# A change to a kernel

A Trainium2 kernel in raw Bass. Each change is traced through the code before it is run; then its result is given, and at the end why.

## The inputs

From the reference program:

~~~python
kernel_name = 'mk_gnn_resnorm_d4_gnn_r8_10d1a4'
~~~

The reference program's inputs, by name, type and shape:

~~~text
x: float32 [1250, 512]
src: int32 [21250]
dst: int32 [21250]
edge_attr_512: float32 [21250, 512]
L0_gnn_W1: float32 [512, 512]
L0_gnn_b1: float32 [512]
L0_gnn_W2: float32 [512, 512]
L0_gnn_b2: float32 [512]
L1_gnn_W1: float32 [512, 256]
L1_gnn_b1: float32 [256]
L1_gnn_W2: float32 [256, 512]
L1_gnn_b2: float32 [512]
L2_gnn_W: float32 [512, 512]
L2_gnn_b: float32 [512]
L3_gnn_W1: float32 [512, 512]
L3_gnn_b1: float32 [512]
L3_gnn_W2: float32 [512, 512]
L3_gnn_b2: float32 [512]
L3_gnn_gamma: float32 [512]
L3_gnn_beta: float32 [512]
~~~

## The kernel

This version passes the check below. Parts that the changes do not touch are left out, as marked.

~~~python
from contextlib import ExitStack
import concourse.bass as bass
from concourse import mybir
F32 = mybir.dt.float32
F32R = mybir.dt.float32r
BF16 = mybir.dt.bfloat16
F16 = mybir.dt.float16
I32 = mybir.dt.int32
ALU = mybir.AluOpType
ACT = mybir.ActivationFunctionType
AX = mybir.AxisListType
P = 128
N = 1250
D = 512
DH = 256
E = 21250
KC = D // P
NT = (N + P - 1) // P
TAIL = N - (NT - 1) * P
TPG = 4
GE = P * TPG
NG = (E + GE - 1) // GE
LAST = E - (NG - 1) * GE
LAST_P, LAST_R = divmod(LAST - P * 2, 2)
W = 38
NCODE = NT * W
CH = 418
CS = CH - 2
NCH = 3
CUTS = [(0, CH), (CH, 2 * CS + 2), (2 * CS + 2, N)]
BLOCK_SPAN = 7
BE = 256
NB = GE // BE
EW = 32
RING = 9
RING_C = 3
HOTS = 4
XRING = 3
ROWS_A = 32
Z_POOL, Z_DVE, Z_ACT = 2, 4, 8
FLAG_AT = 33
ACT_LOS = (2, 1, 2, 1)
NPAIR = NG // 2
LATE = 9
TURN_X = (18, 23)
GROUP_CUTS = (8, 16, 22, 28, 34, 38, NG)
GNODES, SLACK = 30, 24
NODE_CUTS = [0] + [GNODES * g - SLACK for g in GROUP_CUTS[:-1]] + [N]
NCUT = len(NODE_CUTS) - 1
SOON = 16
CMAX = max(b - a for a, b in zip(NODE_CUTS, NODE_CUTS[1:]))
XTILES = 4
TLAG = 3
BN_PARTS = ((0, 2 * P), (2 * P, 6 * P), (6 * P, N))
LN_SETS = ((0, 2), (2, 4), (4, 6), (6, 8), (8, 9), (9, 10))
PE_SUMS = (2, 3, 5, 6, 8, 9)
EPS = 1e-5
assert LAST_P == 1 and LAST_R == 0 and CS * (NCH - 1) + CH == N and NCODE <= 512 and NG == 2 + NT * HOTS and NG % 2 == 0 and NB * EW * 2 == P and not any(g % 2 for g in GROUP_CUTS)
assert BLOCK_SPAN * GE + 1 <= 4096 and BE < LAST < GE and (TPG * 2 + 3) * NG <= 512
def rows(j):
    return P if j < NT - 1 else TAIL
def gnn_kernel(nc, x, src, dst, edge_attr, w01, b01, w02, b02, w11, b11, w12, b12, w2, b2,
               w31, b31, w32, b32, gamma, beta, out, x3_dram):
    with ExitStack() as ctx:
        cursor = [(nc.sbuf_base + 31) // 32 * 32]
        def place(nbytes):
            at = cursor[0]
            cursor[0] += (nbytes + 31) // 32 * 32
            return at
        def at(name, shape, dtype, offset):
            return nc.alloc_sbuf_tensor_at(name, shape, dtype, offset=offset)
        def sb(name, shape, dtype):
            size = 2 if dtype in (BF16, F16) else 4
            n = 1
            for s in shape[1:]:
                n *= s
            return at(name, shape, dtype, place(n * size))
        def sem(name):
            return ctx.enter_context(nc.semaphore(name))
# ... lines 80 to 87 left out
        w2_s = sb("w2_s", [P, KC, D], F32)
        w01_s, w02_s = (at(n, [P, KC, D], F32, r_w + i * KC * D * 4) for i, n in enumerate(("w01_s", "w02_s")))
        w31_s, w32_s = (at(n, [P, KC, D], F32, r_w + i * KC * D * 4) for i, n in enumerate(("w31_s", "w32_s")))
        counts = at("counts", [P, NT, N], F32R, r_c)
        countsT = at("countsT", [P, NT, N], F32R, r_a)
        counts_x = at("counts_x", [P, NT, N], F32, r_c)
        countsT_x = at("countsT_x", [P, NT, N], F32, r_a)
        def f32(ap):
            return ap if ap.dtype == F32 else ap.bitcast(F32)
        def diagonal_of(c):
            main = c[:, :, :].rearrange("p j n -> p (j n)")[:, 0:(NT - 1) * (N + P)].rearrange("p (j r) -> p j r", r=N + P)[:, :, 0:P]
            return main, c[:, NT - 1, (NT - 1) * P:N]
        xT0 = at("xT0", [P, KC, N], F32, r_z)
        u_hi = at("u_hi", [P, NT, D], F32R, r_h)
# ... lines 102 to 148 left out
        def ea_slot(i):
            early = z2_lo_at // (TPG * D * 4)
            if early <= i < early + RING_C:
                return at(f"ea{i}", [P, TPG, D], F32, r_c + (XRING + i - early) * TPG * D * 4)
            return at(f"ea{i}", [P, TPG, D], F32, r_a + (i if i < early else i - RING_C) * TPG * D * 4)
# ... lines 154 to 162 left out
        cols = sb("cols", [P, 5, KC], F32)
# ... lines 164 to 169 left out
        hot_w = at("hot_w", [P, RING, TPG, EW], F32, w11_at)
        assert RING * TPG * EW <= 3 * D and w11_at + 4 * D * 4 <= w2_at
        zn = at("zn", [P, 2, D], F32, w2_at)
        h1 = at("h1", [P, KC, CMAX], F32, w2_at + 2 * D * 4)
        assert 2 * D + KC * CMAX <= KC * D
        base_i = sb("base_i", [1, 1 + NB, NG], I32)
# ... lines 176 to 190 left out
        degt = sb("degt", [P, 4, NT], F32)
        bn_st = sb("bn_st", [P, KC, NCUT, 6], F32)
        bn_mv = sb("bn_mv", [P, KC, 2], F32)
        bn_t = sb("bn_t", [P, 4, KC], F32)
        assert cursor[0] <= nc.sbuf_usable_end, cursor[0] - nc.sbuf_usable_end
        ps = ctx.enter_context(nc.psum_tensor("ps", [P, 8, 512], F32))
# ... lines 197 to 226 left out
        x3_copied = sem("x3_copied")
        pre_done, h1_ready, h2_done = sem("pre_done"), sem("h1_ready"), sem("h2_done")
        ea_loaded = [sem(f"ea_loaded{i}") for i in range(RING)]
        xg_loaded = [[sem(f"xg_loaded{i}_{r}") for r in range(TPG)] for i in range(XRING)]
# ... lines 231 to 237 left out
        w02_split, w2_split = sem("w02_split"), sem("w2_split")
        h1_hi0_ready, h1_f0_ready, z2_hi_ready = sem("h1_hi0_ready"), sem("h1_f0_ready"), sem("z2_hi_ready")
        h2_ready, bn_step, bn_sq, bn_ready = (
            sem("h2_ready"), sem("bn_step"), sem("bn_sq"), sem("bn_ready"))
        bn_calc, mv3_set = sem("bn_calc"), sem("mv3_set")
        std3_ready, rstd3_ready, nmr3_ready = sem("std3_ready"), sem("rstd3_ready"), sem("nmr3_ready")
        hn_dve, hn_act = sem("hn_dve"), sem("hn_act")
        def last_sum(j):
            return ps[0:rows(j), (j + 4) % 8, :] if j in PE_SUMS else xn[0:rows(j), j, :]
        out_stored = sem("out_stored")
        def node_rows(t):
            return t[0:(NT - 1) * P, :].rearrange("(j p) d -> p j d", p=P)
        def w_view(t):
            return t.rearrange("(k p) n -> p k n", p=P)
        def feature_cols(t):
            return t.rearrange("(c p) -> p c", p=P)
        def ea_rows(g):
            return edge_attr[g * GE:(g + 1) * GE, :].rearrange("(b p r) d -> p b (r d)", b=NB, r=2)
        def at_chunk(q):
            return GROUP_CUTS[q] + (1 if NCUT - 3 <= q < NCUT - 1 else 3)
        def pair_at(m):
            return 2 * m + (3 if m >= SOON else 4)
        def chunk_of(j):
            return (j * P + rows(j) - 1) // CS if j < NT - 1 else NCH - 1
        def act_lo(g):
            return range(TPG - ACT_LOS[g % HOTS], TPG)
        def tile_rows(g, r):
            return LAST_P if g == NG - 1 and r >= 2 else P
        def halves(i):
            return 2 * i, 2 * i + 1
        def chunk_ready(q):
            return 2 * GROUP_CUTS[q]
        def load_rows(queue, name, t):
            for a, b in ((0, ROWS_A), (ROWS_A, NG - 1)):
                queue.dma_start(row[name][a:b, :], t[a * GE:b * GE].rearrange("(g e) -> g e", e=GE)).then_inc(rows_loaded[name], 16)
            queue.dma_start(row[name][NG - 1:NG, 0:LAST], t[(NG - 1) * GE:E].rearrange("(a e) -> a e", a=1)).then_inc(rows_loaded[name], 16)
        block = ctx.enter_context(nc.Block())
        @block.sync
        def _(sp):
# ... lines 277 to 282 left out
            sp.dma_start(xn[0:TAIL, NT - 1, :], x[(NT - 1) * P:N, :]).then_inc(x_loaded[3], 16)
            sp.dma_start(cols[:, 0, :], feature_cols(b01), allow_slow_non_contiguous=True).then_inc(cols_loaded, 16)
            sp.dma_start(w02_s[:, :, :], w_view(w02)).then_inc(w02_loaded, 16)
            for t, b in ((b02_b, b02), (b11_b, b11), (b12_b, b12), (b2_b, b2)):
# ... lines 287 to 289 left out
            sp.dma_start(w2_s[:, :, :], w_view(w2)).then_inc(w2_loaded, 16)
            for i, b in enumerate((b31, b32, gamma, beta)):
                sp.dma_start(cols[:, 1 + i, :], feature_cols(b), allow_slow_non_contiguous=True).then_inc(cols_loaded, 16)
            sp.wait_ge(g_ready, NT)
            sp.dma_start(w31_s[:, :, :], w_view(w31)).then_inc(w3_loaded, 16)
            sp.dma_start(w32_s[:, :, :], w_view(w32)).then_inc(w3_loaded, 16)
            sp.wait_ge(agg_done[2], NCH * KC)
            def load(g):
                s = g % RING
                if g >= RING:
                    sp.wait_ge(scat_done, g - RING + 1)
                if g < NG - 1:
                    sp.dma_start(ea[s][:, :, :].rearrange("p (b r) d -> p b (r d)", b=NB), ea_rows(g)).then_inc(ea_loaded[s], 16)
                    return
                e0 = g * GE
                sp.dma_start(ea[s][:, 0:2, :].rearrange("p r d -> p (r d)"),
                             edge_attr[e0:e0 + BE, :].rearrange("(p r) d -> p (r d)", r=2)).then_inc(ea_loaded[s], 16)
                sp.dma_start(ea[s][0:LAST_P, 2:4, :].rearrange("p r d -> p (r d)"),
                             edge_attr[e0 + BE:e0 + BE + 2 * LAST_P, :].rearrange("(p r) d -> p (r d)", r=2)).then_inc(ea_loaded[s], 16)
# ... lines 309 to 342 left out
            def lo_hots(g):
                slot = g % HOTS
                if g >= HOTS:
                    pool.wait_ge(cnt_done, g - HOTS + 1)
                for r in range(act_lo(g)[0]):
                    ins = pool.tensor_scalar(hot_lo[:, slot, r, :], iota_n[:, 0:P], src_loT[:, r, g:g + 1], None, ALU.is_equal)
                ins.then_inc(lo_ready, 1)
# ... lines 350 to 376 left out
                def fix_load(g, r, attrs):
                    n = g * TPG + r
                    pool.tensor_copy(idx4[:, 0, 0:1], srcT_i[:, r:r + 1, bass.ds(g, 1)].rearrange("p a b -> p (a b)")).then_inc(fix_idx, 1)
                    pool.wait_ge(fix_idx, n + 1)
                    pool.sem_inc(idx_seen, 1)
                    pool.indirect_dma_start(out=xg[:, 0, 0, :], out_offset=None, in_=x3_dram[:, :],
                                            in_offset=bass.IndirectOffsetOnAxis(ap=idx4[:, 0, 0:1], axis=0)).then_inc(fix_x, 16)
                    pool.dma_start(xg[0:attrs.shape[0], 1, 0, :], attrs).then_inc(fix_e, 16)
                    pool.wait_ge(fix_added, n * KC + KC + 1)
# ... lines 386 to 393 left out
            def gather(g):
                slot = g % XRING
                for r in range(TPG if g < NG - 1 else 2):
                    if g >= XRING:
                        pool.wait_ge(add_done, TPG * (g - XRING) + r + 1)
                    pool.indirect_dma_start(out=xg[:, slot, r, :], out_offset=None, in_=x3_dram[:, :],
                                            in_offset=bass.IndirectOffsetOnAxis(ap=srcT_i[:, r, g:g + 1], axis=0)).then_inc(xg_loaded[slot][r], 16)
# ... lines 401 to 403 left out
        def _(act):
            def evac_T(n, j, dst_t):
                act.wait_ge(xT_done, n + 1)
                act.copy(dst_t[:, :, P * j:P * j + rows(j)],
                         ps[:, n % 2, :].rearrange("p (c n) -> p c n", c=KC)[:, :, 0:rows(j)]).then_inc(xT_evac, 1)
# ... lines 409 to 422 left out
            def act_hots(g):
                slot = g % HOTS
                if g >= HOTS:
                    act.wait_ge(cnt_done, g - HOTS + 1)
                for i, r in enumerate(act_lo(g)):
                    act.activation(hot_abs[:, slot, i, :], iota_n[:, 0:P], ACT.Abs, bias=src_loT[:, r, g:g + 1], scale=-1.0).then_inc(abs_ready, 1)
                for i, r in enumerate(act_lo(g)):
                    abs_made[0] += 1
                    act.wait_ge(abs_ready, abs_made[0])
                    ins = act.activation(hot_lo[:, slot, r, :], hot_abs[:, slot, i, :], ACT.Relu, bias=one_s[:, 0:1], scale=-1.0)
                ins.then_inc(act_lo_ready, 1)
            def evac_u(j):
                act.wait_ge(u_done, j + 1)
                act.copy(u_hi[0:rows(j), j, :], ps[0:rows(j), 2 + j % 2, :])
                act.copy(u_f[0:rows(j), j, :], ps[0:rows(j), 2 + j % 2, :]).then_inc(u_evac, 1)
# ... lines 438 to 448 left out
            def evac_agg(layer, nc_, emit):
                with act.Fori(0, NCH) as i:
                    for cc in range(nc_):
                        act.wait_ge(agg_done[layer], i * nc_ + cc + 1)
                        emit(cc, bass.ds(i * CS, CH))
# ... lines 454 to 456 left out
            act.wait_ge(cols_loaded, 80)
            evac_agg(0, KC, lambda cc, n: act.activation(h1_hi0[:, cc, n], ps[:, cc, 0:CH], ACT.Relu, bias=cols[:, 0, cc:cc + 1])
                     .then_inc(h1_hi0_ready, 1))
            act.wait_ge(w1_loaded, 32)
            act.copy(w11_hi[:, :, :], w11_s[:, :, :]).then_inc(w11_split, 1)
            def sqrt_var(n):
                act.wait_ge(ln_step, 2 * n + 2)
                act.activation(std[:, n % 2:n % 2 + 1], mv[:, n % 2, 1:2], ACT.Sqrt, bias=eps_s[:, 0:1]).then_inc(std_ready, 1)
            def copy_x1(j):
                act.wait_ge(xT_done, NT + j + 1)
                if j >= XTILES:
                    act.wait_ge(g_done, j - XTILES + 1)
                act.copy(x1_hi[:, j % XTILES, :, 0:rows(j)],
                         ps[:, 4 + j % 2, :].rearrange("p (c n) -> p c n", c=KC)[:, :, 0:rows(j)]).then_inc(x1_hi_ready, 1)
            def norm_and_turn(cT):
                for j in range(NT - 1):
                    sqrt_var(j)
                for t in range(3 * NT):
                    j, q = divmod(t, 3)
                    act.wait_ge(t_done, t + 1)
                    n0, n1 = 4 * P * q, min(4 * P * (q + 1), N)
                    act.copy(cT[0:rows(j), j, n0:n1], ps[0:rows(j), t % 4, 0:n1 - n0]).then_inc(t_evac, 1)
                    if t == 2:
                        sqrt_var(NT - 1)
                    if t in TURN_X:
                        copy_x1(TURN_X.index(t))
# ... lines 483 to 488 left out
            def relu_g(j):
                act.wait_ge(g_read, j + 1)
                act.activation(g_hi[0:rows(j), j, :], g_f[0:rows(j), j % 4, :], ACT.Relu)
                act.activation(g_f[0:rows(j), j % 4, :], g_f[0:rows(j), j % 4, :], ACT.Relu).then_inc(g_relu, 1)
            for j in range(len(TURN_X), NT):
                copy_x1(j)
# ... lines 495 to 504 left out
            def scale_x(j):
                act.wait_ge(x_ready, NT + j + 1)
                if j >= 2:
                    act.wait_ge(xs_ready, j - 1)
                if j == 0:
                    act.wait_ge(deg_ready, 1)
                act.activation(xs_f[0:rows(j), j % 2, :], xn[0:rows(j), j, :], ACT.Copy, scale=deg[0:rows(j), 1, j:j + 1])
                act.activation(xs_hi[0:rows(j), j, :], xn[0:rows(j), j, :], ACT.Copy, scale=deg[0:rows(j), 1, j:j + 1]).then_inc(xs_done, 1)
# ... lines 513 to 529 left out
            act.copy(hT[:, :, :], x3T[:, :, :]).then_inc(x3_copied, 1)
            def rectify(g):
                s = g % RING
                act.wait_ge(add_done, TPG * g + TPG)
                if g < NG - 1:
                    act.activation(ea[s][:, :, :], ea[s][:, :, :], ACT.Relu).then_inc(relu_done, 1)
                    return
                act.activation(ea[s][:, 0:2, :], ea[s][:, 0:2, :], ACT.Relu)
                act.activation(ea[s][0:LAST_P, 2:4, :], ea[s][0:LAST_P, 2:4, :], ACT.Relu).then_inc(relu_done, 1)
            def evac_pair(m):
                act.wait_ge(scat_done, 2 * m + 2)
                if m >= 2:
                    act.wait_ge(turn_done, m - 1)
                act.copy(zn[:, m % 2, :], ps[:, 4 + m % 2, :]).then_inc(zn_ready, 1)
            def hidden_chunk(q, f):
                n = NODE_CUTS[q + 1] - NODE_CUTS[q]
                act.wait_ge(pre_done, q * KC + f + 1)
                if q and f == 0:
                    act.wait_ge(h2_done, q * KC)
                act.activation(h1[:, f, 0:n], ps[:, 2 + f % 2, 0:n], ACT.Relu, bias=cols[:, 1, f:f + 1]).then_inc(h1_ready, 1)
            for g in range(NG + LATE):
                if g < NG:
                    rectify(g)
                if g % 2 == 0 and 2 <= g <= NG:
                    evac_pair(g // 2 - 1)
                for q in range(NCUT):
                    if g in (at_chunk(q) + 1, at_chunk(q) + 2):
                        for f in halves(g - at_chunk(q) - 1):
                            hidden_chunk(q, f)
            act.wait_ge(bn_step, 2 * KC)
            act.activation(bn_t[:, 0, :], bn_mv[:, :, 1:2].rearrange("p c a -> p (c a)"), ACT.Sqrt, bias=eps_s[:, 0:1]).then_inc(bn_sq, 1)
            act.wait_ge(bn_ready, 1)
            for n0, n1 in BN_PARTS:
                for cc in range(KC // 2, KC):
                    ins = act.activation(hT[:, cc, n0:n1], hT[:, cc, n0:n1], ACT.Identity, bias=bn_t[:, 3, cc:cc + 1], scale=bn_t[:, 2, cc:cc + 1])
                ins.then_inc(hn_act, 1)
            def normalise(i):
                act.wait_ge(nmr3_ready, i + 1)
                for j in range(*LN_SETS[i]):
                    act.activation(xn[0:rows(j), j, :], last_sum(j), ACT.Identity, bias=nmr3[0:rows(j), j:j + 1],
                                   scale=rstd3[0:rows(j), j:j + 1]).then_inc(x_ready, 1)
            for i, (a, b) in enumerate(LN_SETS):
                act.wait_ge(ln_step, 2 * (3 * NT + b))
                act.activation(std3[:, a:b], mv3[:, a:b, 1:2].rearrange("p j a -> p (j a)"), ACT.Sqrt, bias=eps_s[:, 0:1]).then_inc(std3_ready, 1)
                if i:
                    normalise(i - 1)
            normalise(len(LN_SETS) - 1)
        @block.vector
        def _(dve):
            steps = [0]
            def step(ins):
                steps[0] += 1
                ins.then_inc(prep, 1)
                dve.wait_ge(prep, steps[0])
            dve.memset(row["dst_i"][ROWS_A:NG, BE:GE], -1).then_inc(row_pad, 1)
            dve.memset(row["src_i"][ROWS_A:NG, BE:GE], 0).then_inc(row_pad, 1)
# ... lines 586 to 599 left out
            srcT = tabT[:, TPG:2 * TPG, :]
            step(dve.tensor_scalar(hiT_i[:, :, :], srcT_i[:, :, :], P.bit_length() - 1, None, ALU.logical_shift_right))
            dve.scalar_tensor_tensor(out=src_loT[:, :, :], in0=hiT_i[:, :, :], scalar=float(-P), in1=srcT,
                                     op0=ALU.mult, op1=ALU.add).then_inc(idx_ready, 1)
# ... lines 604 to 610 left out
            def counts_check(i):
                if i == 0:
                    dve.tensor_scalar(ltT[:, :, :], codeT[:, :, :], 1.0, None, ALU.is_ge).then_inc(checked, 1)
                if i == 1:
                    dve.wait_ge(checked, 1)
# ... lines 616 to 626 left out
                if i == 5:
                    dve.wait_ge(checked, 4)
                    dve.tensor_scalar(flag3[:, 2:3], flag3[:, 1:2], float(E), None, ALU.is_lt).then_inc(checked, 1)
                if i == 6:
                    dve.wait_ge(checked, 5)
# ... lines 632 to 636 left out
            def edge_windows():
                valid = valid_w[:, :, :]
                step(dve.tensor_tensor(relwT[:, :, :].rearrange("p (b r) g -> p b r g", b=NB), dstT.rearrange("p (b r) g -> p b r g", b=NB),
                                       base2_b.unsqueeze(2).to_broadcast([P, NB, 2, NG]), ALU.subtract))
                step(dve.tensor_scalar(valid, relwT[:, :, :], 0.0, None, ALU.is_ge))
                step(dve.scalar_tensor_tensor(out=valid, in0=relwT[:, :, :], scalar=float(EW), in1=valid, op0=ALU.is_lt, op1=ALU.mult))
                dve.tensor_reduce(bad_col[:, 1:2], valid.rearrange("p t g -> p (t g)"), AX.X, ALU.add).then_inc(bad_ready, 1)
            def order_check():
                lo_b, hi_b = (tabT[0:1, 2 * TPG + i, :] for i in (1, 2))
                cut1 = NG + NG - 1
                dve.tensor_tensor(gap[:, 0:NG], hi_b, lo_b, ALU.subtract)
                dve.tensor_tensor(gap[:, NG:cut1], lo_b[:, 1:NG], hi_b[:, 0:NG - 1], ALU.subtract)
                step(dve.tensor_tensor(gap[:, cut1:cut1 + NG // 2 - 1], lo_b[:, 2:NG:2],
                                       iota_n[0:1, 2 * GNODES - SLACK:GNODES * NG - SLACK:2 * GNODES], ALU.subtract))
                step(dve.tensor_reduce(flag3[:, 0:1], gap[:, :], AX.X, ALU.min))
            def join_flags():
                dve.wait_ge(bad_turned, 2)
                step(dve.tensor_reduce(flag3[:, 1:2], ps[0:1, 2, 0:P], AX.X, ALU.add))
                step(dve.tensor_scalar(flag3[:, 2:3], flag3[:, 1:2], float(E), None, ALU.is_lt))
                step(dve.scalar_tensor_tensor(out=flag3[:, 3:4], in0=flag3[:, 0:1], scalar=0.0, in1=flag3[:, 2:3],
                                              op0=ALU.is_lt, op1=ALU.max))
                dve.tensor_copy(flag_i[:, 1:2], flag3[:, 3:4]).then_inc(flag_ready, 1)
            dve.wait_ge(consts, 6)
            def code_hots(g):
                slot = g % HOTS
                if g >= HOTS:
                    dve.wait_ge(cnt_done, g - HOTS + 1)
                for r in range(TPG):
                    ins = dve.tensor_scalar(hot_code[:, slot, r, :], iota_c[:, :], codeT[:, r, g:g + 1], None, ALU.is_equal)
                ins.then_inc(hot_ready, 1)
            def add_counts(g):
                base = dve.value_load(base_i[0:1, 0, g:g + 1], min_val=0, max_val=N - W)
                if g + 2 < NG:
                    code_hots(g + 2)
                dve.wait_ge(cnt_done, g + 1)
                if g:
                    dve.wait_ge(cnt_added, g)
                win = counts[:, :, bass.ds(base, W)]
                dve.tensor_tensor(win, ps[:, 4 + g % HOTS, 0:NCODE].rearrange("p (h w) -> p h w", h=NT), f32(win), ALU.add).then_inc(cnt_added, 1)
            def low_u(j):
                dve.wait_ge(u_evac, j + 1)
                dve.tensor_tensor(u_lo[0:rows(j), j, :], u_f[0:rows(j), j, :], f32(u_hi[0:rows(j), j, :]),
                                  ALU.subtract).then_inc(u_ready, 1)
# ... lines 680 to 690 left out
            def diagonal(c, op, done):
                for d, i in zip(diagonal_of(c), (ident[:, :].unsqueeze(1).to_broadcast([P, NT - 1, P]), ident[:, 0:TAIL])):
                    dve.tensor_tensor(d, f32(d), i, op).then_inc(done, 1)
            def low_h0(c):
                for n in range(NCH * KC):
                    i, cc = divmod(n, KC)
                    nodes = slice(i * CS, i * CS + CH)
                    dve.wait_ge(h1_hi0_ready, n + 1)
                    dve.tensor_scalar(h1_f0[:, n % 2, :], ps[:, cc, 0:CH], cols[:, 0, cc:cc + 1], 0.0, ALU.add, ALU.max).then_inc(h1_f0_ready, 1)
                    dve.wait_ge(h1_f0_ready, n + 1)
                    dve.tensor_tensor(h1_lo0[:, cc, nodes], h1_f0[:, n % 2, :], h1_hi0[:, cc, nodes].bitcast(F32),
# ... lines 702 to 706 left out
            def in_degrees(c, cT):
                dve.tensor_reduce(deg[:, 2, 0:NT - 1], f32(cT[:, 0:NT - 1, :]), AX.X, ALU.add).then_inc(deg_step, 1)
                dve.tensor_reduce(deg[0:TAIL, 2, NT - 1:NT], f32(cT[0:TAIL, NT - 1, :]), AX.X, ALU.add).then_inc(deg_step, 1)
                diagonal(c, ALU.subtract, diag_taken)
# ... lines 711 to 714 left out
            with dve.If(irregular > 0):
# ... lines 716 to 718 left out
                with dve.Fori(0, TPG * NG) as t:
                    dve.tensor_scalar(fixc_dst[:, :], iota_n[:, :], ends[:, bass.ds(t, 1)], None, ALU.is_equal)
                    for h in range(NT):
                        dve.tensor_scalar(fixc_src[:, 0:rows(h)], iota_n[:, P * h:P * h + rows(h)],
                                          ends[:, bass.ds(t + TPG * NG, 1)], None, ALU.is_equal).then_inc(fixc_hot, 1)
                        dve.wait_ge(fixc_done, t * NT + h + 1)
                        for q, (n0, n1) in enumerate(CUTS):
# ... lines 726 to 736 left out
            def ln_begin(n, j, y_sum):
                dve.wait_ge(y_done, n + 1)
                y_sum(xn[0:rows(j), j, :], ps[0:rows(j), 4 + n % 2, :]).then_inc(y_read, 1)
                dve.wait_ge(y_read, n + 1)
                dve.bn_stats(stats[0:rows(j), n % 2, :], xn[0:rows(j), j, :]).then_inc(ln_step, 1)
                dve.wait_ge(ln_step, 2 * n + 1)
                dve.bn_aggr(mv[0:P if j < NT - 1 else TAIL, n % 2, :], stats[0:rows(j), n % 2, :]).then_inc(ln_step, 1)
            def ln_finish(n, j):
                dve.wait_ge(std_ready, n + 1)
                dve.reciprocal(rstd[0:rows(j), n % 2:n % 2 + 1], std[0:rows(j), n % 2:n % 2 + 1]).then_inc(rstd_ready, 1)
                dve.wait_ge(rstd_ready, n + 1)
                dve.tensor_scalar(xn[0:rows(j), j, :], xn[0:rows(j), j, :], mv[0:rows(j), n % 2, 0:1], rstd[0:rows(j), n % 2:n % 2 + 1],
                                  ALU.subtract, ALU.mult).then_inc(x_ready, 1)
            def layer_norm(layer, before, y_sum):
                for j in range(NT):
                    before(j)
                    ln_begin(NT * layer + j, j, y_sum(j))
                    if j:
                        ln_finish(NT * layer + j - 1, j - 1)
                ln_finish(NT * layer + NT - 1, NT - 1)
            def plus_x(j):
                return lambda xr, y: dve.tensor_tensor(xr, y, xr, ALU.add)
            layer_norm(0, lambda j: dve.wait_ge(xb_ready[0], j + 1), plus_x)
            edge_windows()
            order_check()
            def hidden_in(j):
                dve.wait_ge(x1_hi_ready, j + 1)
                dve.tensor_tensor(x1_lo[:, j % XTILES, :, 0:rows(j)], ps[:, 4 + j % 2, :].rearrange("p (c n) -> p c n", c=KC)[:, :, 0:rows(j)],
                                  x1_hi[:, j % XTILES, :, 0:rows(j)].bitcast(F32), ALU.subtract).then_inc(xT_evac, 1)
            def hidden_out(j):
                dve.wait_ge(g_done, j + 1)
                if j >= 4:
                    dve.wait_ge(g_ready, j - 3)
                dve.tensor_tensor(g_f[0:rows(j), j % 4, :], ps[0:rows(j), 6 + j % 2, 0:DH], b11_b[0:rows(j), :], ALU.add).then_inc(g_read, 1)
                dve.wait_ge(xT_done, NT + j + 1)
                dve.scalar_tensor_tensor(out=xn[0:rows(j), j, :], in0=b12_b[0:rows(j), :], scalar=deg[0:rows(j), 0, j:j + 1],
                                         in1=xn[0:rows(j), j, :], op0=ALU.mult, op1=ALU.add).then_inc(xb_ready[1], 1)
# ... lines 774 to 806 left out
            with dve.If(irregular > 0):
                with dve.Fori(0, NG) as g:
                    for rr in range(TPG):
                        n = g * TPG + rr
                        if rr == 0:
                            dve.wait_ge(fix_x, g * (16 * TPG) + 16)
                            dve.wait_ge(fix_e, g * (16 * TPG) + 16)
                        else:
                            dve.wait_ge(fix_x, g * (16 * TPG) + 16 * (rr + 1))
                            dve.wait_ge(fix_e, g * (16 * TPG) + 16 * (rr + 1))
                        dve.tensor_tensor(xg[:, 0, 0, :], xg[:, 0, 0, :], xg[:, 1, 0, :], ALU.add).then_inc(fix_msg, 1)
                        dve.wait_ge(fix_msg, n * 2 + 1)
                        dve.tensor_scalar(xg[:, 0, 0, :], xg[:, 0, 0, :], 0.0, None, ALU.max)
                        dve.tensor_scalar(fix_hot[:, :], iota_n[:, :],
                                          tabT[:, rr:rr + 1, bass.ds(g, 1)].rearrange("p a b -> p (a b)"), None,
                                          ALU.is_equal).then_inc(fix_msg, 1)
                        for cc in range(KC):
                            dve.wait_ge(fix_done, n * KC + cc + 1)
                            for q, (n0, n1) in enumerate(CUTS):
                                ins = dve.tensor_tensor(x3T[:, cc, n0:n1], ps[:, q, 0:n1 - n0], x3T[:, cc, n0:n1], ALU.add)
                            ins.then_inc(fix_added, 1)
                            dve.wait_ge(fix_added, n * KC + cc + 2)
                dve.memset(base_i[:, 1:1 + NB, :], N - EW).then_inc(win_cleared, 1)
                dve.memset(relwT[:, :, :], -1.0).then_inc(win_cleared, 1)
                dve.wait_ge(win_cleared, 2)
            dve.memset(mv3[:, :, :], 1.0).then_inc(mv3_set, 1)
            def add_rows(g):
                s, slot = g % RING, g % XRING
                dve.wait_ge(ea_loaded[s], 16 * (g // RING + 1) + 16 * (g == NG - 1))
                for r in range(TPG):
                    if g == NG - 1 and r >= 2:
                        dve.wait_ge(end_loaded[r - 2], 16)
                    else:
                        dve.wait_ge(xg_loaded[slot][r], 16 * (g // XRING + 1))
                    n = tile_rows(g, r)
                    dve.tensor_tensor(ea[s][0:n, r, :], ea[s][0:n, r, :], xg[0:n, slot, r, :], ALU.add).then_inc(add_done, 1)
                if g >= RING:
                    dve.wait_ge(scat_done, g - RING + 1)
                dve.tensor_tensor(hot_w[:, s, :, :], iota_n[:, 0:EW].unsqueeze(1).to_broadcast([P, TPG, EW]),
                                  relwT[:, :, g:g + 1].to_broadcast([P, TPG, EW]), ALU.is_equal).then_inc(win_ready, 1)
            def add_pair(m):
                bases = [dve.value_load(base_i[0:1, 1 + j % NB, 2 * m + j // NB:2 * m + j // NB + 1], min_val=0, max_val=N - EW)
                         for j in range(4)]
                dve.wait_ge(turn_done, m + 1)
                for j in range(4):
                    if m or j:
                        dve.wait_ge(win_added, 4 * m + j)
                    win = x3T[:, :, bass.ds(bases[j], EW)]
                    dve.tensor_tensor(win, win, ps[:, 6 + m % 2, :].rearrange("p (c w) -> p c w", c=KC)[:, :, EW * j:EW * j + EW],
                                      ALU.add).then_inc(win_added, 1)
            def add_chunk(q, cc):
                n0, n1 = NODE_CUTS[q], NODE_CUTS[q + 1]
                n = q * KC + cc
                dve.wait_ge(h2_done, n + 1)
                dve.scalar_tensor_tensor(out=hT[:, cc, n0:n1], in0=ps[:, cc % 2, 0:n1 - n0], scalar=cols[:, 2, cc:cc + 1],
                                         in1=hT[:, cc, n0:n1], op0=ALU.add, op1=ALU.add).then_inc(h2_ready, 1)
                dve.wait_ge(h2_ready, n + 1)
                ins = dve.bn_stats(bn_st[:, cc, q, :], hT[:, cc, n0:n1])
                if q == NCUT - 1:
                    ins.then_inc(bn_step, 1)
            for g in range(NG + LATE):
                if g < NG:
                    add_rows(g)
                for m in range(NPAIR):
                    if g == pair_at(m):
                        add_pair(m)
                for q in range(NCUT - 1):
                    if g in (at_chunk(q) + 5, at_chunk(q) + 7):
                        for cc in halves((g - at_chunk(q) - 5) // 2):
                            add_chunk(q, cc)
            for cc in range(KC):
                add_chunk(NCUT - 1, cc)
                dve.wait_ge(bn_step, 2 * cc + 1)
                dve.bn_aggr(bn_mv[:, cc, :], bn_st[:, cc, :, :].rearrange("p q s -> p (q s)")).then_inc(bn_step, 1)
            dve.wait_ge(bn_sq, 1)
            dve.reciprocal(bn_t[:, 1, :], bn_t[:, 0, :]).then_inc(bn_calc, 1)
            dve.wait_ge(bn_calc, 1)
            dve.tensor_tensor(bn_t[:, 2, :], bn_t[:, 1, :], cols[:, 3, :], ALU.mult).then_inc(bn_calc, 1)
            dve.wait_ge(bn_calc, 2)
            dve.tensor_tensor(bn_t[:, 1, :], bn_mv[:, :, 0:1].rearrange("p c a -> p (c a)"), bn_t[:, 2, :], ALU.mult).then_inc(bn_calc, 1)
            dve.wait_ge(bn_calc, 3)
            dve.tensor_tensor(bn_t[:, 3, :], cols[:, 4, :], bn_t[:, 1, :], ALU.subtract).then_inc(bn_ready, 1)
            dve.wait_ge(bn_ready, 1)
            dve.wait_ge(mv3_set, 1)
            def apply_bn(i):
                n0, n1 = BN_PARTS[i]
                for cc in range(KC // 2):
                    ins = dve.tensor_scalar(hT[:, cc, n0:n1], hT[:, cc, n0:n1], bn_t[:, 2, cc:cc + 1], bn_t[:, 3, cc:cc + 1], ALU.mult, ALU.add)
                ins.then_inc(hn_dve, 1)
            def last_stats(j):
                n = 3 * NT + j
                dve.wait_ge(y_done, n + 1)
                if j not in PE_SUMS:
                    dve.tensor_tensor(xn[0:rows(j), j, :], ps[0:rows(j), (j + 4) % 8, :], xn[0:rows(j), j, :], ALU.add).then_inc(y_read, 1)
                    dve.wait_ge(y_read, 3 * NT + sum(i not in PE_SUMS for i in range(j + 1)))
                dve.bn_stats(stats[0:rows(j), n % 2, :], last_sum(j)).then_inc(ln_step, 1)
                dve.wait_ge(ln_step, 2 * n + 1)
                dve.bn_aggr(mv3[0:rows(j), j, :], stats[0:rows(j), n % 2, :]).then_inc(ln_step, 1)
            def last_scale(i):
                a, b = LN_SETS[i]
                dve.wait_ge(std3_ready, i + 1)
                dve.reciprocal(rstd3[:, a:b], std3[:, a:b]).then_inc(rstd3_ready, 1)
                dve.wait_ge(rstd3_ready, i + 1)
                dve.scalar_tensor_tensor(out=nmr3[:, a:b], in0=mv3[:, a:b, 0:1].rearrange("p j a -> p (j a)"), scalar=-1.0, in1=rstd3[:, a:b],
                                         op0=ALU.mult, op1=ALU.mult).then_inc(nmr3_ready, 1)
            apply_bn(0)
            apply_bn(1)
            for i, (a, b) in enumerate(LN_SETS):
                for j in range(a, b):
                    last_stats(j)
                if i == 0:
                    apply_bn(2)
                else:
                    last_scale(i - 1)
            last_scale(len(LN_SETS) - 1)
        @block.tensor
        def _(pe):
            def transpose_x(n, j, src_t, ready, bank=0):
                ready(j)
                if n >= 2:
                    pe.wait_ge(xT_evac, n - 1)
                for cc in range(KC):
                    ins = pe.transpose(ps[:, bank + n % 2, P * cc:P * cc + rows(j)], src_t[0:rows(j), j, P * cc:P * cc + P],
                                       ident[0:rows(j), 0:rows(j)])
                ins.then_inc(xT_done, 1)
# ... lines 932 to 943 left out
            def turn_x(j):
                transpose_x(j, j, xn, lambda j: pe.wait_ge(x_loaded[j // 3], 16))
            turn_x(0)
            turn_x(1)
            def count_group(g):
                slot = g % HOTS
                pe.wait_ge(hot_ready, g + 1)
                pe.wait_ge(lo_ready, g + 1)
                pe.wait_ge(act_lo_ready, g + 1)
                if g >= HOTS:
                    pe.wait_ge(cnt_added, g - HOTS + 1)
                for r in range(TPG):
                    ins = pe.matmul(ps[:, 4 + slot, 0:NCODE], hot_lo[:, slot, r, :], hot_code[:, slot, r, :],
                                    start=(r == 0), stop=(r == TPG - 1))
                ins.then_inc(cnt_done, 1)
# ... lines 959 to 977 left out
            def general_counts():
                pe.sem_inc(fixc_added, 1)
                with pe.Fori(0, TPG * NG) as t:
                    for h in range(NT):
                        pe.wait_ge(fixc_hot, t * NT + h + 1)
                        pe.wait_ge(fixc_added, t * NT + h + 1)
                        for q, (n0, n1) in enumerate(CUTS):
                            ins = pe.matmul(ps[0:rows(h), 4 + q, 0:n1 - n0], fixc_src[:, 0:rows(h)], fixc_dst[:, n0:n1],
                                            start=True, stop=True)
                        ins.then_inc(fixc_done, 1)
            def aggregate(layer, blocks, parts, adj, ready):
                def products(parts, rhs, cc, n, first, last):
                    pairs = [(part, j) for j in range(NT) for part in parts]
                    for m, (part, j) in enumerate(pairs):
                        if cc == 0 and part is parts[0]:
                            pe.wait_ge(ready[0] if first else ready[1], j + 1)
                        ins = pe.matmul(ps[:, cc, 0:CH], part[0:rows(j), j, P * cc:P * cc + P], rhs[0:rows(j), j, n],
                                        start=(first and m == 0), stop=(last and m == len(pairs) - 1))
                    if last:
                        ins.then_inc(agg_done[layer], 1)
                def chunks(parts, rhs):
                    with pe.Fori(0, NCH) as i:
                        n = bass.ds(i * CS, CH)
                        for cc in range(blocks):
                            pe.wait_ge(agg_evac[layer], i * blocks + cc + 1)
                            products(parts if layer else parts[0:1], rhs, cc, n, True, layer > 0)
                        if layer == 0:
                            for cc in range(blocks):
                                products(parts[1:2], rhs, cc, n, False, True)
                chunks(parts, adj)
            def project(parts, kc, j, n):
                if n >= 2:
                    pe.wait_ge(y_read, n - 1)
                pairs = [(act_t, w, k) for act_t, w in parts for k in range(kc)]
                for m, (act_t, w, k) in enumerate(pairs):
                    ins = pe.matmul(ps[0:rows(j), 4 + n % 2, :], act_t[:, k, P * j:P * j + rows(j)], w[:, k, :],
                                    start=(m == 0), stop=(m == len(pairs) - 1))
                ins.then_inc(y_done, 1)
            def turn_x1(j):
                transpose_x(NT + j, j, xn, lambda j: pe.wait_ge(x_ready, j + 1), 4)
            def turn_counts(c):
                for t in range(3 * NT):
                    j, q = divmod(t, 3)
                    if t in TURN_X:
                        pe.wait_ge(y_read, NT)
                        turn_x1(TURN_X.index(t))
                    if t >= 4:
                        pe.wait_ge(t_evac, t - 3)
                    for i in range(4 * q, min(4 * q + 4, NT)):
                        ins = pe.transpose(ps[0:rows(j), t % 4, P * (i - 4 * q):P * (i - 4 * q) + rows(i)],
                                           f32(c[0:rows(i), i, P * j:P * j + rows(j)]), ident[0:rows(i), 0:rows(i)])
                    ins.then_inc(t_done, 1)
            def hidden(j):
                pe.wait_ge(xT_evac, NT + j + 1)
                if j >= 2:
                    pe.wait_ge(g_read, j - 1)
                pairs = [(t, w, k) for t, w in ((x1_hi, w11_hi), (x1_hi, w11_lo), (x1_lo, w11_hi)) for k in range(KC)]
                for m, (t, w, k) in enumerate(pairs):
                    ins = pe.matmul(ps[0:rows(j), 6 + j % 2, 0:DH], t[:, j % XTILES, k, 0:rows(j)], w[:, k, :],
                                    start=(m == 0), stop=(m == len(pairs) - 1))
                ins.then_inc(g_done, 1)
            def through_layers(regular):
                c, cT = (counts, countsT) if regular else (counts_x, countsT_x)
                def cut(*parts):
                    return [part if regular else part[:, :, :].bitcast(F32) for part in parts]
# ... lines 1043 to 1090 left out
            with pe.If(irregular > 0):
                pe.wait_ge(xT_evac, 3 * NT)
                pe.sem_inc(fix_added, 1)
                with pe.Fori(0, NG) as g:
                    for r in range(TPG):
                        n = g * TPG + r
                        pe.wait_ge(fix_msg, n * 2 + 2)
                        for cc in range(KC):
                            pe.wait_ge(fix_added, n * KC + cc + 1)
                            for q, (n0, n1) in enumerate(CUTS):
                                ins = pe.matmul(ps[:, q, 0:n1 - n0], xg[:, 0, 0, P * cc:P * cc + P], fix_hot[:, n0:n1],
                                                start=True, stop=True)
# ... lines 1103 to 1105 left out
            pe.wait_ge(w3_loaded, 32)
            def scatter(g):
                pe.wait_ge(relu_done, g + 1)
                pe.wait_ge(win_ready, g + 1)
                if g % 2 == 0 and g >= 4:
                    pe.wait_ge(zn_ready, g // 2 - 1)
                for r in range(2):
                    for b in range(NB):
                        at_w = EW * (g % 2 * NB + b)
                        ins = pe.matmul(ps[at_w:at_w + EW, 4 + g // 2 % 2, :], hot_w[:, g % RING, 2 * b + r, :], ea[g % RING][:, 2 * b + r, :],
                                        start=(r == 0), stop=(r == 1))
                ins.then_inc(scat_done, 1)
            def turn(m):
                pe.wait_ge(zn_ready, m + 1)
                if m >= 2:
                    pe.wait_ge(win_added, 4 * (m - 1))
                for cc in range(KC):
                    ins = pe.transpose(ps[:, 6 + m % 2, P * cc:P * cc + P], zn[:, m % 2, P * cc:P * cc + P], ident[:, :])
                ins.then_inc(turn_done, 1)
            def pre_chunk(q, f):
                n0, n1 = NODE_CUTS[q], NODE_CUTS[q + 1]
                if f == 0:
                    pe.wait_ge(win_added, chunk_ready(q))
                if q * KC + f >= 2:
                    pe.wait_ge(h1_ready, q * KC + f - 1)
                for k in range(KC):
                    ins = pe.matmul(ps[:, 2 + f % 2, 0:n1 - n0], w31_s[:, k, P * f:P * f + P], x3T[:, k, n0:n1],
                                    start=(k == 0), stop=(k == KC - 1))
                ins.then_inc(pre_done, 1)
            def out_chunk(q, cc):
                n = NODE_CUTS[q + 1] - NODE_CUTS[q]
                pe.wait_ge(h1_ready, q * KC + KC)
                if q * KC + cc >= 2:
                    pe.wait_ge(h2_ready, q * KC + cc - 1)
                for k in range(KC):
                    ins = pe.matmul(ps[:, cc % 2, 0:n], w32_s[:, k, P * cc:P * cc + P], h1[:, k, 0:n],
                                    start=(k == 0), stop=(k == KC - 1))
                ins.then_inc(h2_done, 1)
            for g in range(NG + LATE):
                if g < NG:
                    scatter(g)
                if g % 2 == 0 and 2 <= g <= NG:
                    turn(g // 2 - 1)
                for q in range(NCUT):
                    if g in (at_chunk(q), at_chunk(q) + 1):
                        for f in halves(g - at_chunk(q)):
                            pre_chunk(q, f)
                    if g in (at_chunk(q) + 3, at_chunk(q) + 5):
                        for cc in halves((g - at_chunk(q) - 3) // 2):
                            out_chunk(q, cc)
            for j in range(NT):
                for i, (n0, n1) in enumerate(BN_PARTS):
                    if n0 == j * P:
                        pe.wait_ge(hn_dve, i + 1)
                        pe.wait_ge(hn_act, i + 1)
                if j >= 8:
                    pe.wait_ge(y_read, 3 * NT + sum(i not in PE_SUMS for i in range(j - 7)))
                y = ps[0:rows(j), (j + 4) % 8, :]
                if j in PE_SUMS:
                    for cc in range(KC):
                        cols_c = slice(P * cc, P * cc + P)
                        pe.matmul(y[:, cols_c], ident[0:rows(j), 0:rows(j)], xn[0:rows(j), j, cols_c], start=True, stop=False)
                        ins = pe.matmul(y[:, cols_c], hT[:, cc, P * j:P * j + rows(j)], ident[:, :], start=False, stop=True)
                else:
                    for cc in range(KC):
                        ins = pe.transpose(y[:, P * cc:P * cc + P], hT[:, cc, P * j:P * j + rows(j)], ident[:, :])
                ins.then_inc(y_done, 1)
_INS = ['x', 'src', 'dst', 'edge_attr_512', 'L0_gnn_W1', 'L0_gnn_b1', 'L0_gnn_W2', 'L0_gnn_b2', 'L1_gnn_W1', 'L1_gnn_b1',
        'L1_gnn_W2', 'L1_gnn_b2', 'L2_gnn_W', 'L2_gnn_b', 'L3_gnn_W1', 'L3_gnn_b1', 'L3_gnn_W2', 'L3_gnn_b2',
        'L3_gnn_gamma', 'L3_gnn_beta']
_OUTS = [((1250, 512), 'float32')]
def kernel(**inputs):
# ... lines 1178 to 1183 left out
    for name in _INS:
        a = _np.ascontiguousarray(inputs[name])
        arrays[f"in_{name}_dram"] = a
        args.append(nc.dram_tensor(f"in_{name}_dram", a.shape, _mybir.dt.from_np(a.dtype), kind="ExternalInput").ap())
    for i, (shape, dtype) in enumerate(_OUTS):
        dt = _mybir.dt.from_np(_np.dtype(dtype))
        args.append(nc.dram_tensor(f"out_{i}_dram", shape, dt, kind="ExternalOutput").ap())
    args.append(nc.dram_tensor("x3_dram", (1250, 512), _mybir.dt.float32, kind="Internal").ap())
    gnn_kernel(nc, *args)
    r = _run(nc, [arrays], core_ids=[0])
    got = tuple(r.results[0][f"out_{i}_dram"] for i in range(len(_OUTS)))
    return got[0]
~~~

## The check

Each version is built for the chip and then run in the instruction-level simulator with its race detector on. The run must end, and the outputs must be finite and agree with the reference within bounds. A version can fail by a data race, a semaphore race, a deadlock, NaN or inf, wrong values, a read of memory that it has not written, or a refusal by the build. The simulator fills memory that was never written with NaN and refuses most reads of bytes that still belong to an earlier tile.

## Change 1, to the kernel above

~~~diff
--- before.py
+++ after.py
@@ -41,13 +41,19 @@
 FLAG_AT = 33
 ACT_LOS = (2, 1, 2, 1)
 NPAIR = NG // 2
-LATE = 9
 TURN_X = (18, 23)
-GROUP_CUTS = (8, 16, 22, 28, 34, 38, NG)
+GROUP_CUTS = (8, 16, 22, 28, 34, 38, 40, NG)
 GNODES, SLACK = 30, 24
 NODE_CUTS = [0] + [GNODES * g - SLACK for g in GROUP_CUTS[:-1]] + [N]
 NCUT = len(NODE_CUTS) - 1
 SOON = 16
+TURN_SOON = 18
+PRE_AT = ((11, 12), (19, 20), (25, 26), (31, 32), (35, 36), (38, 39), (40, 40))
+HIDDEN_AT = ((12, 13), (20, 21), (26, 27), (32, 33), (36, 37), (39, 40))
+OUT_AT = ((14, 16), (22, 24), (28, 30), (34, 36), (37, 38))
+ADD_AT = ((16, 18), (24, 26), (30, 32), (36, 38), (39, 40), (41, None))
+H1_COL = [0] * 6 + [NODE_CUTS[6] - NODE_CUTS[5], 0]
+H1_FREE = [0, 1, 2, 3, 4, 5, 5, 6]
 CMAX = max(b - a for a, b in zip(NODE_CUTS, NODE_CUTS[1:]))
 XTILES = 4
 TLAG = 3
@@ -253,8 +259,8 @@
             return t.rearrange("(c p) -> p c", p=P)
         def ea_rows(g):
             return edge_attr[g * GE:(g + 1) * GE, :].rearrange("(b p r) d -> p b (r d)", b=NB, r=2)
-        def at_chunk(q):
-            return GROUP_CUTS[q] + (1 if NCUT - 3 <= q < NCUT - 1 else 3)
+        def pieces(steps, g):
+            return [(q, 2 * i + c) for q, at_step in enumerate(steps) for i in range(2) if at_step[i] == g for c in range(2)]
         def pair_at(m):
             return 2 * m + (3 if m >= SOON else 4)
         def chunk_of(j):
@@ -545,17 +551,23 @@
                 n = NODE_CUTS[q + 1] - NODE_CUTS[q]
                 act.wait_ge(pre_done, q * KC + f + 1)
                 if q and f == 0:
-                    act.wait_ge(h2_done, q * KC)
-                act.activation(h1[:, f, 0:n], ps[:, 2 + f % 2, 0:n], ACT.Relu, bias=cols[:, 1, f:f + 1]).then_inc(h1_ready, 1)
-            for g in range(NG + LATE):
-                if g < NG:
-                    rectify(g)
-                if g % 2 == 0 and 2 <= g <= NG:
+                    act.wait_ge(h2_done, H1_FREE[q] * KC)
+                act.activation(h1[:, f, H1_COL[q]:H1_COL[q] + n], ps[:, 2 + f % 2, 0:n], ACT.Relu, bias=cols[:, 1, f:f + 1]).then_inc(h1_ready, 1)
+            for g in range(NG):
+                rectify(g)
+                if g % 2 == 0 and 2 <= g < 2 * TURN_SOON + 2:
                     evac_pair(g // 2 - 1)
-                for q in range(NCUT):
-                    if g in (at_chunk(q) + 1, at_chunk(q) + 2):
-                        for f in halves(g - at_chunk(q) - 1):
-                            hidden_chunk(q, f)
+                for q, f in pieces(HIDDEN_AT, g):
+                    hidden_chunk(q, f)
+                    if g == 2 * TURN_SOON + 1 and f == KC - 1:
+                        evac_pair(TURN_SOON)
+                if g == 2 * TURN_SOON + 3:
+                    evac_pair(TURN_SOON + 1)
+            for f in range(KC):
+                hidden_chunk(NCUT - 2, f)
+            evac_pair(NPAIR - 1)
+            for f in range(KC):
+                hidden_chunk(NCUT - 1, f)
             act.wait_ge(bn_step, 2 * KC)
             act.activation(bn_t[:, 0, :], bn_mv[:, :, 1:2].rearrange("p c a -> p (c a)"), ACT.Sqrt, bias=eps_s[:, 0:1]).then_inc(bn_sq, 1)
             act.wait_ge(bn_ready, 1)
@@ -833,7 +845,7 @@
             def add_rows(g):
                 s, slot = g % RING, g % XRING
                 dve.wait_ge(ea_loaded[s], 16 * (g // RING + 1) + 16 * (g == NG - 1))
-                for r in range(TPG):
+                for r in range(TPG) if g < NG - 1 else (2, 3, 0, 1):
                     if g == NG - 1 and r >= 2:
                         dve.wait_ge(end_loaded[r - 2], 16)
                     else:
@@ -864,16 +876,22 @@
                 ins = dve.bn_stats(bn_st[:, cc, q, :], hT[:, cc, n0:n1])
                 if q == NCUT - 1:
                     ins.then_inc(bn_step, 1)
-            for g in range(NG + LATE):
-                if g < NG:
-                    add_rows(g)
-                for m in range(NPAIR):
+            for g in range(NG):
+                add_rows(g)
+                for m in range(TURN_SOON):
                     if g == pair_at(m):
                         add_pair(m)
-                for q in range(NCUT - 1):
-                    if g in (at_chunk(q) + 5, at_chunk(q) + 7):
-                        for cc in halves((g - at_chunk(q) - 5) // 2):
-                            add_chunk(q, cc)
+                if g == 2 * TURN_SOON + 2:
+                    add_pair(TURN_SOON)
+                if g == NG - 1:
+                    add_pair(NPAIR - 2)
+                for q, cc in pieces(ADD_AT, g):
+                    add_chunk(q, cc)
+            add_chunk(NCUT - 3, 2)
+            add_pair(NPAIR - 1)
+            add_chunk(NCUT - 3, 3)
+            for cc in range(KC):
+                add_chunk(NCUT - 2, cc)
             for cc in range(KC):
                 add_chunk(NCUT - 1, cc)
                 dve.wait_ge(bn_step, 2 * cc + 1)
@@ -1138,21 +1156,32 @@
                 if q * KC + cc >= 2:
                     pe.wait_ge(h2_ready, q * KC + cc - 1)
                 for k in range(KC):
-                    ins = pe.matmul(ps[:, cc % 2, 0:n], w32_s[:, k, P * cc:P * cc + P], h1[:, k, 0:n],
+                    ins = pe.matmul(ps[:, cc % 2, 0:n], w32_s[:, k, P * cc:P * cc + P], h1[:, k, H1_COL[q]:H1_COL[q] + n],
                                     start=(k == 0), stop=(k == KC - 1))
                 ins.then_inc(h2_done, 1)
-            for g in range(NG + LATE):
-                if g < NG:
-                    scatter(g)
-                if g % 2 == 0 and 2 <= g <= NG:
+            for g in range(NG):
+                if g in (2 * TURN_SOON + 2, 2 * TURN_SOON + 4):
                     turn(g // 2 - 1)
-                for q in range(NCUT):
-                    if g in (at_chunk(q), at_chunk(q) + 1):
-                        for f in halves(g - at_chunk(q)):
-                            pre_chunk(q, f)
-                    if g in (at_chunk(q) + 3, at_chunk(q) + 5):
-                        for cc in halves((g - at_chunk(q) - 3) // 2):
-                            out_chunk(q, cc)
+                scatter(g)
+                if g % 2 == 0 and 2 <= g < 2 * TURN_SOON + 2:
+                    turn(g // 2 - 1)
+                if g == NG - 2:
+                    for cc in range(2):
+                        out_chunk(NCUT - 3, cc)
+                for q, cc in pieces(OUT_AT, g):
+                    out_chunk(q, cc)
+                for q, f in pieces(PRE_AT, g):
+                    pre_chunk(q, f)
+            out_chunk(NCUT - 3, 2)
+            turn(NPAIR - 1)
+            out_chunk(NCUT - 3, 3)
+            out_chunk(NCUT - 2, 0)
+            for f in range(KC):
+                pre_chunk(NCUT - 1, f)
+            for cc in range(1, KC):
+                out_chunk(NCUT - 2, cc)
+            for cc in range(KC):
+                out_chunk(NCUT - 1, cc)
             for j in range(NT):
                 for i, (n0, n1) in enumerate(BN_PARTS):
                     if n0 == j * P:
~~~

### Trace

1. Hunks in order.
 - Constants: `LATE` goes; `GROUP_CUTS` gains 40; new tables `TURN_SOON`, `PRE_AT`, `HIDDEN_AT`, `OUT_AT`, `ADD_AT`, `H1_COL`, `H1_FREE`. Touches `NODE_CUTS`, `NCUT`, `bn_st`.
 - `at_chunk` is replaced by `pieces`.
 - ACT: `hidden_chunk` gets a column offset into `h1` and a table value for its `h2_done` wait; the loop ends at NG, and `evac_pair` 18 to 20 move.
 - DVE: `add_rows(41)` takes r in the order 2, 3, 0, 1.
 - DVE loop: pairs 18, 19, 20 and the `add_chunk` calls are re-placed (`turn_done`, `win_added`, `h2_done`, `h2_ready`).
 - PE: `out_chunk` reads the `h1` offset; the loop re-places `turn`, `out_chunk`, `pre_chunk` (PSUM banks 0 to 7; `zn_ready`, `win_added`, `h1_ready`, `h2_ready`).

2. Numbers. NG = 42, NPAIR = 21, KC = 4. `NODE_CUTS` = 0, 216, 456, 636, 816, 996, 1116, 1176, 1250, so NCUT = 8 and CMAX = 240. `bn_st` grows from 672 to 768 bytes per partition, which is small; a space total cannot be formed from the printed lines. All 8 slots of `bn_st` are written by `add_chunk` for q = 0..7 before `bn_aggr` reads them.

3. Is the new cut at node 1176 protected? `order_check` compares `lo_b[:, 2:NG:2]` with `iota_n[0:1, 2 * GNODES - SLACK:...:2 * GNODES]`, that is 30g - 24 for every even g from 2 to 40. Group 40 is included, with bound 1176. `chunk_ready(6)` is 80 = pairs 0..19, and `chunk_ready(7)` is 84 = all 21 pairs. The data condition is covered by a check that already exists.

4. Does `h1` get overwritten early? Chunk 5 takes columns 0..120, chunk 6 takes 120..180, chunk 7 takes 0..74. Chunks 5 and 6 wait for `h2_done` ≥ 20, so chunk 4 (180 wide) has been read. Chunk 7 waits for 24, so chunk 5 has been read, and chunk 6's columns do not meet it. The `H1_FREE` entries close this.

5. Event order of the chunk counters. On ACT, `h1_ready` goes q = 0..5 in the loop, then 6, then 7. On PE, `pre_done` goes 0..6, then 7; `h2_done` goes 0..4, then (5,0), (5,1) at g = 40, then the tail. On DVE, `h2_ready` goes 0..4, (5,0), (5,1) at g = 41, then the tail. All are monotone in q·4 + index, so each count means what the waits assume.

6. Early trip, chunk 1 at g = 22: PE does out(1,0), which waits for `h2_ready` ≥ 4·1 + 0 - 1 = 3, meaning add(0,2). `ADD_AT[0]` = (16, 18) puts add(0,2) at DVE g = 18. There, no pair precedes it that needs a PE trip past 22. This progresses.

7. The late trips, written out.
 PE: g=34: scatter, turn 16, out(3,0..1). g=35: scatter, pre(4,0..1). g=36: scatter, turn 17, out(3,2..3), pre(4,2..3). g=37: scatter, out(4,0..1). g=38: turn 18, scatter, out(4,2..3), pre(5,0..1).
 ACT: g=36: rectify, evac 17, hidden(4,0..1). g=37: rectify, hidden(4,2..3), evac 18.
 DVE: g=35: rows, pair 16. g=36: rows, add(3,0..1). g=37: rows, pair 17. g=38: rows, pair 18, add(3,2..3).

8. PE g = 35 and 36. pre(4,0) needs `win_added` ≥ 68 = pairs 0..16; pair 16 at DVE g = 35 needs `turn_done` ≥ 17, which turn 16 at PE g = 34 gives. out(3,2) needs `h2_ready` ≥ 13, out(3,3) needs 14; add(3,0) and add(3,1) at DVE g = 36 give those after rows 36 only. hidden(4,0) needs `h2_done` ≥ 16, met by out(3,3), which PE issues before pre(4,2). These trips run through.

9. PE g = 37: can out(4,0) start? Its lines are `if q * KC + cc >= 2:` and `pe.wait_ge(h2_ready, q * KC + cc - 1)`, so it waits for `h2_ready` ≥ 15. `h1_ready` ≥ 20 is met by hidden(4,3) at ACT g = 37. Count on `h2_ready`: chunks 0, 1, 2 give 12, add(3,0) and add(3,1) give 14. The fifteenth increment is add(3,2), by `ADD_AT[3]` = (36, 38) at DVE g = 38.

10. What stands before add(3,2) on the DVE queue? In trip 38 the code runs `add_rows(g)`, then `if g == 2 * TURN_SOON + 2:` `add_pair(TURN_SOON)`, and only then `for q, cc in pieces(ADD_AT, g):`. 2·18 + 2 = 38, so `add_pair(18)` comes first, with `dve.wait_ge(turn_done, m + 1)`, that is `turn_done` ≥ 19.

11. Who supplies the nineteenth `turn_done`? The in-loop condition `2 <= g < 2 * TURN_SOON + 2` reaches g = 36, turn 17, count 18. turn(18) is issued by `if g in (2 * TURN_SOON + 2, 2 * TURN_SOON + 4):` at PE g = 38. PE executes in program order up to a blocked wait, and it is blocked at g = 37 in out(4,0). So PE at 37 waits for add(3,2); DVE at 38 waits in pair 18 for turn 18; turn 18 stands behind PE's own wait. That is a closed cycle.

12. Could something else break it? In the printed code only `add_chunk` increments `h2_ready` and only `turn` increments `turn_done`. Before the change out(4,0) stood at g = at_chunk(4) + 3 = 38, after turn 18 of the same trip, and pair 18 stood at pair_at(18) = 39, behind add(3,2). Both orders have been reversed. TensorE's reorder window, by the Trainium skill's TensorE page, pulls only LDWEIGHTS ahead; matmuls stay in program order, so turn 18 cannot overtake.

13. Remaining places. `add_rows(41)` in the order 2, 3, 0, 1 still makes four increments of `add_done`; ACT waits for all 168. The gather for g = 41 issues only r = 0, 1, waiting on group 38's adds, which the DVE issues before. Banks: evac 18 reads bank 4 while scatter 38 writes bank 5, and scatter 40 waits for `zn_ready` ≥ 19; no collision arises. ACT waits at rectify 38 or 39 and would stop with the others. `through_layers` and `low_h0` are partly left out, but they precede this stage and the verdict does not rest on them.

14. Weighing. The `h1` columns, counters and cuts hold. The cycle of steps 9 to 11 depends on counts and program order only, so every schedule meets it, and no earlier fault was found. Forecast: PE halts in out_chunk(4,0) at g = 37 and DVE in add_pair(18) at g = 38, a deadlock.

Verdict before the run: it deadlocks (chance of passing: 3 in 100).

### Result

The version deadlocked.

~~~text
DeadlockException: Deadlock detected!
simulate(): machine quiescent with 22 timeline(s) still parked — deadlock:
  Core 0: DVE waits for PE, PE waits for DVE.
  The program has branches, so an instruction said to be still to come may never run.
  Core 0: DVE is stuck at I-5914 (EventSemaphore, just before kernel.py:867): turn_done (Sem203) is 18 and must be >= 19. PE I-9928 (Matmult, kernel.py:1141) would add 1, but comes 13 instructions after I-9913, where PE is stuck; 2 more instructions would add to it.
  Core 0: PE is stuck at I-9913 (Matmult, kernel.py:1159): h2_ready (Sem219) is 14 and must be >= 15. DVE I-5939 (TensorScalarPtr, kernel.py:873) would add 1, but comes 9 instructions after I-5914, where DVE is stuck; 17 more instructions would add to it.
  Core 0: PL is stuck at I-10200 (EventSemaphore, just after kernel.py:405): barrier_Pool_Activation_PE_DVE_SP_gather (Sem96) is 0 and must be >= 4. SP I-10197 (Drain, just after kernel.py:331) would add 1, but comes 12 instructions after I-307, wher
~~~

## Trying a fix

Steps 9 to 11 found this cycle: DVE's `turn_done` of 18 against 19 is `add_pair(18)` at g = 38, and PE's `h2_ready` of 14 against 15 is `out_chunk(4, 0)` at g = 37. The message is cut in PL's line. `add_chunk(3, 2)` must precede pair 18; moving the pair leaves the new PE order intact.

~~~diff
--- before.py
+++ after.py
@@ -882,10 +882,10 @@
                     if g == pair_at(m):
                         add_pair(m)
-                if g == 2 * TURN_SOON + 2:
-                    add_pair(TURN_SOON)
                 if g == NG - 1:
                     add_pair(NPAIR - 2)
                 for q, cc in pieces(ADD_AT, g):
                     add_chunk(q, cc)
+                if g == 2 * TURN_SOON + 2:
+                    add_pair(TURN_SOON)
             add_chunk(NCUT - 3, 2)
             add_pair(NPAIR - 1)
~~~

`add_chunk(3, 2)` and `add_chunk(3, 3)` need only `h2_done` 15 and 16 from PE trip 36. They raise `h2_ready` to 16, so PE passes trip 37 and issues turn 18. Pair 18 then brings `win_added` to 76 for `pre_chunk(5, 0)`. Recounting trips 38 to 41 and the tail finds each wait supplied. No buffer moves. The remaining risk is a race in the new tail that the halt hid, or something in left-out lines. Chance of passing: 88 in 100.

The patched version passed the check.

The run confirms that moving pair 18 behind the chunk adds of trip 38 ends the deadlock, and that no race or wrong value showed in the trips behind it; the patched version was not run on a chip. The patch cures the fault and weakens no wait. It gives up only that pair 18 goes ahead of `add_chunk(3, 2)` and `add_chunk(3, 3)`; the tables and the PE order stay. By count no other printed place needs mending.

## Why change 1 failed

The rule shows in the message, which places each missing increment behind the instruction where its own engine is stuck: a queue blocked in a wait issues nothing behind it. Before the change, out_chunk(4,0) stood behind turn 18 in trip 38, and pair 18 stood in trip 39 behind add_chunk(3,2). A chip would hang too, since neither wait can be satisfied.

The trace in hindsight. The cause was the right one, and steps 9 to 11 decided it. Step 12 holds on recount: before the change, out_chunk(4,0) stood in trip 35 + 3 = 38 and pair 18 in trip 39. Step 13's "rectify 38 or 39" can be narrowed to 39: `add_rows(38)` comes before `add_pair(18)` and brings `add_done` to 156, which rectify 38 needs. Steps 3, 4 and 5 recount correctly; the failing run stops before their last trips, but the patched version keeps every line they rest on and passes. No second fault showed, and no deciding step rested on left-out lines.

To carry over. When hand-written trip tables reorder work on several engines, write out each engine's queue around the moved calls. For every wait, check that its increment does not stand behind another wait that can be met, directly or through further engines, only by an instruction behind the first wait.
